# A change to a kernel

A Trainium2 kernel in Tile for eight cores. Each change is traced through the code before it is run; then its result is given, and at the end why.

## The inputs

From the reference program:

~~~python
kernel_name = 'mk_seq_postln_d1_jaxref_r8_15bff9'
_drawn_inputs = setup_float32
def setup_float32(seed: int=0):
    np.random.seed(seed)
    _w = jnp.asarray
    def _L0_attn_setup():
        import jax, jax.numpy as jnp
        import numpy as np
        B, S, E, H = (2, 256, 128, 16)
        D = E // H
        key = jax.random.key(0)
        k1, k2, k3 = jax.random.split(key, 3)
        x = jax.random.normal(k1, (B, S, E), dtype=jnp.float32)
        lim_qkv = np.sqrt(6.0 / (E + 3 * E)).astype(np.float32)
        lim_out = np.sqrt(6.0 / (E + E)).astype(np.float32)
        w_qkv = jax.random.uniform(k2, (E, 3 * E), jnp.float32, -lim_qkv, lim_qkv)
        w_out = jax.random.uniform(k3, (E, E), jnp.float32, -lim_out, lim_out)
        return {'x': x, 'w_qkv': w_qkv, 'w_out': w_out}
    _L0_attn_in = _L0_attn_setup()
    def _L0_ffn_setup():
        import jax, jax.numpy as jnp
        import numpy as np
        B, S = (4, 256)
        D_MODEL, D_FF, N_EXPERTS, TOP_K = (128, 512, 8, 2)
        T = B * S
        CAPACITY_FACTOR, MIN_CAP = (1.25, 4)
        CAP = max(int(CAPACITY_FACTOR * (T * TOP_K / N_EXPERTS)), MIN_CAP)
        key = jax.random.key(0)
        ks = jax.random.split(key, 6)
        def w(k, shape, fan):
            return jax.random.normal(k, shape, jnp.float32) * fan ** (-0.5)
        return {'x': jax.random.normal(ks[0], (B, S, D_MODEL), jnp.float32), 'Wr': w(ks[1], (D_MODEL, N_EXPERTS), D_MODEL), 'W1': w(ks[2], (N_EXPERTS, D_MODEL, D_FF), D_MODEL), 'b1': jnp.zeros((N_EXPERTS, D_FF), jnp.float32), 'W2': w(ks[3], (N_EXPERTS, D_FF, D_MODEL), D_FF), 'b2': jnp.zeros((N_EXPERTS, D_MODEL), jnp.float32), 'fw1': w(ks[4], (D_MODEL, D_FF), D_MODEL), 'fb1': jnp.zeros((D_FF,), jnp.float32), 'fw2': w(ks[5], (D_FF, D_MODEL), D_FF), 'fb2': jnp.zeros((D_MODEL,), jnp.float32)}
    _L0_ffn_in = _L0_ffn_setup()
    _d = {'L0_attn_x': _L0_attn_in['x'], 'L0_attn_w_qkv': _L0_attn_in['w_qkv'], 'L0_attn_w_out': _L0_attn_in['w_out'], 'L0_ffn_Wr': _L0_ffn_in['Wr'], 'L0_ffn_W1': _L0_ffn_in['W1'], 'L0_ffn_b1': _L0_ffn_in['b1'], 'L0_ffn_W2': _L0_ffn_in['W2'], 'L0_ffn_b2': _L0_ffn_in['b2'], 'L0_ffn_fw1': _L0_ffn_in['fw1'], 'L0_ffn_fb1': _L0_ffn_in['fb1'], 'L0_ffn_fw2': _L0_ffn_in['fw2'], 'L0_ffn_fb2': _L0_ffn_in['fb2']}
    _x0 = _d['L0_attn_x']
    _d['L0_attn_x'] = jax.random.normal(jax.random.fold_in(jax.random.key(0), 1), (16, 512, 128), dtype=_x0.dtype)
    del _x0
    return _d
def setup_float32(seed=0):
    import zlib
    import numpy as np
    out = dict(_drawn_inputs(seed))
    spreads = {'L0_ffn_b1': (0.0, 0.46),
     'L0_ffn_b2': (0.0, 0.316),
     'L0_ffn_fb1': (0.0, 0.1),
     'L0_ffn_fb2': (0.0, 0.1)}
    factors = {}
    for name, (base, spread) in spreads.items():
        noise = np.random.default_rng([zlib.crc32(name.encode()), seed]).standard_normal(out[name].shape)
        drawn = base * np.exp(spread * noise) if base else spread * noise
        out[name] = jnp.asarray(drawn.astype(out[name].dtype))
    for name, factor in factors.items():
        out[name] = (out[name] * factor).astype(out[name].dtype)
    return out
def setup_inputs():
    return {k: jnp.asarray(v).astype(jnp.bfloat16) for k, v in setup_float32(0).items()}
~~~

## The kernel

This version passes the check below.

~~~python
import numpy as np
import ml_dtypes
from concourse import bass, mybir
from concourse.libnrt import (
    TRN2_NUM_CORES_PER_NODE,
    PhysicalAddress,
    get_dma_mask_from_physical,
    logical_to_physical_core_id,
)
F32 = mybir.dt.float32
BF = mybir.dt.bfloat16
I32 = mybir.dt.int32
ACTF = mybir.ActivationFunctionType
OP = mybir.AluOpType
AX = mybir.AxisListType
POOL = mybir.EngineType.Pool
H, D, E, S, F = 16, 8, 128, 512, 512
GROUPS = [list(range(8))]
def input_shard_spec():
    return {}
CAP = 320
NS = 324
BIG = 16384.0
CBW, CFW = 768 + NS + 128, 20
PW = 545
KEEP = 96
SAFE = 64.0
BURST = 8
FORCE_OFF = False
SCALE = float(1.0 / np.sqrt(np.float32(8.0)))
def _consts():
    ident = np.eye(128)
    onesw = np.zeros((128, 4, 32))
    for i in range(4):
        onesw[:, i, 8 * i : 8 * i + 8] = 1.0
    kk, mm = np.meshgrid(np.arange(128), np.arange(128), indexing="ij")
    after = (kk > mm).astype(float)
    before = (kk < mm).astype(float)
    iota = np.broadcast_to(np.arange(NS) - 160.0, (128, NS))
    cb = np.concatenate(
        [ident, onesw.reshape(128, 128), after, before, BIG * ident, np.ones((128, 128)), iota, (kk // 8 == mm // 8)], axis=1
    ).astype(ml_dtypes.bfloat16)
    p = np.arange(128)
    cf = np.zeros((128, 20), np.float32)
    for i in range(4):
        cf[:, i] = ((p % 32) // 8 == i)
    cf[:, 4:12] = np.arange(8)
    cf[:, 12:20] = 384.0 * np.arange(8) - BIG - 1.0
    return cb, cf
def slow_path(nc, tc, ins, out, cb_d, cf_d):
    x_d = ins["L0_attn_x"]
    with tc.sbuf_pool(name="s_c", bufs=1) as cp, tc.sbuf_pool(name="s_w", bufs=2) as wk, tc.psum_pool(
        name="s_p", bufs=1
    ) as pm, tc.psum_pool(name="s_q", bufs=2) as pq:
        def const(shape, dtype, name, src):
            t = cp.tile(shape, dtype, name="s_" + name)
            nc.sync.dma_start(out=t[:], in_=src)
            return t
        cb = const([128, CBW], BF, "cb", cb_d[:, :])
        cf = const([128, CFW], F32, "cf", cf_d[:, :])
        wqkv = const([128, 384], BF, "wqkv", ins["L0_attn_w_qkv"][:, :])
        wo = const([128, 128], BF, "wo", ins["L0_attn_w_out"][:, :])
        wr = const([128, 8], BF, "wr", ins["L0_ffn_Wr"][:, :])
        w1 = cp.tile([128, 9, 512], BF, name="s_w1")
        w2 = cp.tile([128, 9, 4, 128], BF, name="s_w2")
        b1 = cp.tile([128, 9, 4], BF, name="s_b1")
        b2 = cp.tile([1, 9, 128], BF, name="s_b2")
        for e in range(9):
            a, b_, c_, d_ = (
                (ins["L0_ffn_W1"][e, :, :], ins["L0_ffn_b1"][e, :], ins["L0_ffn_W2"][e, :, :], ins["L0_ffn_b2"][e, :])
                if e < 8
                else (ins["L0_ffn_fw1"][:, :], ins["L0_ffn_fb1"][:], ins["L0_ffn_fw2"][:, :], ins["L0_ffn_fb2"][:])
            )
            nc.sync.dma_start(out=w1[:, e, :], in_=a)
            nc.sync.dma_start(out=b1[:, e, :], in_=b_.rearrange("(c p) -> p c", p=128))
            nc.sync.dma_start(out=w2[:, e, :, :], in_=c_.rearrange("(c p) d -> p c d", p=128))
            nc.sync.dma_start(out=b2[:, e, :], in_=d_.rearrange("(o d) -> o d", o=1))
        b1f = cp.tile([128, 9, 4], F32, name="s_b1f")
        nc.vector.tensor_copy(b1f[:], b1[:])
        ident, before, ones, bigid = cb[:, 0:128], cb[:, 384:512], cb[:, 640:768], cb[:, 512:640]
        ones_row = cb[0:1, 640:768]
        cs = cp.tile([128, 8], F32, name="s_cs")
        csp = pm.tile([128, 8], F32, tag="s_small", name="s_csp")
        nc.tensor.matmul(csp[:], ones, wr[:], start=True, stop=True)
        nc.vector.tensor_copy(cs[:], csp[:])
        wop = pm.tile([128, 128], BF, tag="s_tr", name="s_wop")
        nc.tensor.transpose(wop[:], wo[:], ident)
        woT = cp.tile([128, 128], BF, name="s_woT")
        nc.vector.tensor_copy(woT[:], wop[:])
        wwp = pm.tile([128, 8], F32, tag="s_small", name="s_wwp")
        nc.tensor.matmul(wwp[:], woT[:], wr[:], start=True, stop=True)
        wowr = cp.tile([128, 8], BF, name="s_wowr")
        nc.vector.tensor_copy(wowr[:], wwp[:])
        carry = cp.tile([128, 8], F32, name="s_carry")
        nc.vector.memset(carry[:], 0.0)
        xT = cp.tile([128, 512], BF, name="s_xT")
        kT = cp.tile([128, 512], BF, name="s_kT")
        V = cp.tile([128, 4, 128], BF, name="s_V")
        def norm(z, o):
            st = wk.tile([128, 6], F32, tag="s_st", name="s_st")
            mv = wk.tile([128, 2], F32, tag="s_mv", name="s_mv")
            rs = wk.tile([128, 1], F32, tag="s_rs", name="s_rs")
            nc.vector.bn_stats(st[:], z)
            nc.vector.bn_aggr(mv[:], st[:])
            nc.vector.tensor_scalar(rs[:], mv[:, 1:2], 1e-5, None, op0=OP.add)
            nc.scalar.activation(rs[:], rs[:], ACTF.Sqrt)
            nc.vector.reciprocal(rs[:], rs[:])
            nc.vector.tensor_scalar(o, z, mv[:, 0:1], rs[:], op0=OP.subtract, op1=OP.mult)
            return mv, rs
        with tc.For_i(0, 16, 1) as b:
            xb = wk.tile([128, 4, 128], BF, tag="s_xb", name="s_xb")
            nc.sync.dma_start(out=xb[:], in_=x_d[bass.ds(b, 1), :, :].rearrange("o (c p) e -> p (o c) e", p=128))
            tp = pq.tile([128, 4, 128], BF, tag="s_t4", name="s_xtp")
            for c in range(4):
                nc.tensor.transpose(tp[:, c, :], xb[:, c, :], ident)
            nc.vector.tensor_copy(xT[:], tp[:].rearrange("p c d -> p (c d)"))
            kp = pq.tile([128, 512], F32, tag="s_big", name="s_kp")
            nc.tensor.matmul(kp[:], wqkv[:, 128:256], xT[:], start=True, stop=True)
            nc.vector.tensor_copy(kT[:], kp[:])
            vp = pq.tile([128, 4, 128], F32, tag="s_big", name="s_vp")
            for c in range(4):
                nc.tensor.matmul(vp[:, c, :], xT[:, c * 128 : (c + 1) * 128], wqkv[:, 256:384], start=True, stop=True)
            nc.vector.tensor_copy(V[:], vp[:])
            with tc.For_i(0, 4, 1) as q:
                rows = bass.ds(q * 128, 128)
                xq = wk.tile([128, 128], BF, tag="s_xq", name="s_xq")
                nc.sync.dma_start(out=xq[:], in_=x_d[bass.ds(b, 1), rows, :].rearrange("o p e -> p (o e)"))
                tr = pm.tile([128, 128], BF, tag="s_tr", name="s_xqp")
                nc.tensor.transpose(tr[:], xq[:], ident)
                xqT = wk.tile([128, 128], BF, tag="s_xqT", name="s_xqT")
                nc.vector.tensor_copy(xqT[:], tr[:])
                qp = pm.tile([128, 128], F32, tag="s_acc", name="s_qp")
                nc.tensor.matmul(qp[:], wqkv[:, 0:128], xqT[:], start=True, stop=True)
                qm = wk.tile([128, 4, 128], BF, tag="s_qm", name="s_qm")
                for i in range(4):
                    nc.vector.tensor_scalar(qm[:, i, :], qp[:], cf[:, i : i + 1], None, op0=OP.mult)
                on = wk.tile([128, 128], BF, tag="s_on", name="s_on")
                for h in range(16):
                    g, i = h // 4, h % 4
                    sc = pq.tile([128, 512], F32, tag="s_big", name="s_sc")
                    nc.tensor.matmul(
                        sc[:], qm[32 * g : 32 * g + 32, i, :], kT[32 * g : 32 * g + 32, :], start=True, stop=True
                    )
                    mx = wk.tile([128, 1], F32, tag="s_mx", name="s_mx")
                    nc.vector.tensor_reduce(mx[:], sc[:], axis=AX.X, op=OP.max)
                    nc.vector.tensor_scalar(mx[:], mx[:], -SCALE, None, op0=OP.mult)
                    p = wk.tile([128, 4, 128], BF, tag="s_pr", name="s_pr")
                    sm = wk.tile([128, 1], F32, tag="s_sm", name="s_sm")
                    nc.scalar.activation(
                        p[:].rearrange("p c t -> p (c t)"), sc[:], ACTF.Exp, bias=mx[:], scale=SCALE, accum_out=sm[:]
                    )
                    nc.vector.reciprocal(sm[:], sm[:])
                    tp2 = pq.tile([128, 4, 128], BF, tag="s_t4", name="s_ptp")
                    for c in range(4):
                        nc.tensor.transpose(tp2[:, c, :], p[:, c, :], ident)
                    pT = wk.tile([128, 4, 128], BF, tag="s_pT", name="s_pT")
                    nc.vector.tensor_copy(pT[:], tp2[:])
                    av = pm.tile([128, 8], F32, tag="s_small", name="s_av")
                    for c in range(4):
                        nc.tensor.matmul(av[:], pT[:, c, :], V[:, c, 8 * h : 8 * h + 8], start=c == 0, stop=c == 3)
                    nc.vector.tensor_scalar(on[:, 8 * h : 8 * h + 8], av[:], sm[:], None, op0=OP.mult)
                tr2 = pm.tile([128, 128], BF, tag="s_tr", name="s_onp")
                nc.tensor.transpose(tr2[:], on[:], ident)
                onT = wk.tile([128, 128], BF, tag="s_onT", name="s_onT")
                nc.vector.tensor_copy(onT[:], tr2[:])
                z = pm.tile([128, 128], F32, tag="s_acc", name="s_z")
                nc.tensor.matmul(z[:], xqT[:], ident, start=True, stop=False)
                nc.tensor.matmul(z[:], onT[:], wo[:], start=False, stop=True)
                x1 = wk.tile([128, 128], BF, tag="s_x1", name="s_x1")
                mv, rs = norm(z[:], x1[:])
                lg = pm.tile([128, 8], F32, tag="s_small", name="s_lg")
                nc.tensor.matmul(lg[:], xqT[:], wr[:], start=True, stop=False)
                nc.tensor.matmul(lg[:], onT[:], wowr[:], start=False, stop=True)
                L = wk.tile([128, 8], F32, tag="s_L", name="s_L")
                t8 = wk.tile([128, 8], F32, tag="s_t8", name="s_t8")
                nc.vector.tensor_scalar(t8[:], cs[:], mv[:, 0:1], None, op0=OP.mult)
                nc.vector.tensor_tensor(L[:], lg[:], t8[:], op=OP.subtract)
                nc.vector.tensor_scalar(L[:], L[:], rs[:], None, op0=OP.mult)
                m8 = wk.tile([128, 8], F32, tag="s_m8", name="s_m8")
                i8 = wk.tile([128, 8], mybir.dt.uint32, tag="s_i8", name="s_i8")
                i8f = wk.tile([128, 8], F32, tag="s_i8f", name="s_i8f")
                nc.vector.max(m8[:], L[:])
                nc.vector.max_index(i8[:], m8[:], L[:])
                nc.vector.tensor_copy(i8f[:], i8[:])
                ex = wk.tile([128, 8], F32, tag="s_ex", name="s_ex")
                nc.vector.tensor_scalar(t8[:], m8[:], m8[:, 0:1], None, op0=OP.subtract)
                Z = wk.tile([128, 2], F32, tag="s_Z", name="s_Z")
                nc.scalar.activation(ex[:], t8[:], ACTF.Exp, accum_out=Z[:, 0:1])
                nc.vector.tensor_tensor(Z[:, 1:2], ex[:, 0:1], ex[:, 1:2], op=OP.add)
                nc.vector.tensor_scalar(Z[:, 0:1], Z[:, 0:1], 1e-9, None, op0=OP.mult)
                nc.vector.tensor_tensor(Z[:, 0:1], Z[:, 0:1], Z[:, 1:2], op=OP.max)
                nc.vector.reciprocal(Z[:, 0:1], Z[:, 0:1])
                nc.vector.tensor_scalar(ex[:], ex[:], Z[:, 0:1], None, op0=OP.mult)
                oh = wk.tile([128, 2, 8], F32, tag="s_oh", name="s_oh")
                W = wk.tile([128, 9], F32, tag="s_W", name="s_W")
                for u in range(2):
                    nc.vector.tensor_scalar(oh[:, u, :], cf[:, 4:12], i8f[:, u : u + 1], None, op0=OP.is_equal)
                A = wk.tile([128, 8], BF, tag="s_A", name="s_A")
                nc.vector.tensor_tensor(A[:], oh[:, 0, :], oh[:, 1, :], op=OP.add)
                nc.vector.tensor_scalar(W[:, 0:8], oh[:, 0, :], ex[:, 0:1], None, op0=OP.mult)
                nc.vector.scalar_tensor_tensor(W[:, 0:8], oh[:, 1, :], ex[:, 1:2], W[:, 0:8], op0=OP.mult, op1=OP.add)
                nfb = wk.tile([128, 1], F32, tag="s_nfb", name="s_nfb")
                nc.vector.memset(nfb[:], 1.0)
                for e in range(8):
                    E_ = wk.tile([128, 1], BF, tag="s_E", name="s_E")
                    nc.vector.tensor_tensor(E_[:], A[:, e : e + 1], nfb[:], op=OP.mult)
                    rk = pm.tile([128, 2], F32, tag="s_small", name="s_rk")
                    nc.tensor.matmul(rk[:, 0:1], bigid, E_[:], start=True, stop=False)
                    nc.tensor.matmul(rk[:, 0:1], before, E_[:], start=False, stop=False)
                    nc.tensor.matmul(rk[:, 0:1], ident, E_[:], start=False, stop=True)
                    nc.tensor.matmul(rk[:, 1:2], ones, E_[:], start=True, stop=True)
                    le = wk.tile([128, 1], F32, tag="s_le", name="s_le")
                    nc.vector.tensor_scalar(
                        le[:], rk[:, 0:1], carry[:, e : e + 1], BIG + CAP, op0=OP.add, op1=OP.is_le
                    )
                    nc.vector.tensor_tensor(nfb[:], nfb[:], le[:], op=OP.mult)
                    nc.vector.tensor_tensor(carry[:, e : e + 1], carry[:, e : e + 1], rk[:, 1:2], op=OP.add)
                nc.vector.tensor_scalar(W[:, 0:8], W[:, 0:8], nfb[:], None, op0=OP.mult)
                nc.vector.tensor_scalar(W[:, 8:9], nfb[:], -1.0, 1.0, op0=OP.mult, op1=OP.add)
                tr3 = pm.tile([128, 128], BF, tag="s_tr", name="s_x1p")
                nc.tensor.transpose(tr3[:], x1[:], ident)
                x1T = wk.tile([128, 128], BF, tag="s_x1T", name="s_x1T")
                nc.vector.tensor_copy(x1T[:], tr3[:])
                acc = wk.tile([128, 128], F32, tag="s_accs", name="s_accs")
                nc.vector.tensor_copy(acc[:], x1[:])
                for e in range(9):
                    hp = pq.tile([128, 4, 128], F32, tag="s_big", name="s_hp")
                    hT = wk.tile([128, 4, 128], BF, tag="s_hT", name="s_hT")
                    for f in range(4):
                        nc.tensor.matmul(hp[:, f, :], w1[:, e, f * 128 : (f + 1) * 128], x1T[:], start=True, stop=True)
                        nc.scalar.activation(hT[:, f, :], hp[:, f, :], ACTF.Gelu, bias=b1f[:, e, f : f + 1])
                    yp = pm.tile([128, 128], F32, tag="s_acc", name="s_yp")
                    nc.tensor.matmul(yp[:], ones_row, b2[:, e, :], start=True, stop=False)
                    for f in range(4):
                        nc.tensor.matmul(yp[:], hT[:, f, :], w2[:, e, f, :], start=False, stop=f == 3)
                    nc.vector.scalar_tensor_tensor(
                        acc[:], yp[:], W[:, e : e + 1], acc[:], op0=OP.mult, op1=OP.add
                    )
                o = wk.tile([128, 128], BF, tag="s_o", name="s_o")
                norm(acc[:], o[:])
                nc.sync.dma_start(out=out[bass.ds(b, 1), rows, :].rearrange("o p e -> p (o e)"), in_=o[:])
def kernel(tc, ins, outs):
    nc = tc.nc
    out = outs[0]
    cb_np, cf_np = _consts()
    cb_d = nc.inline_tensor(cb_np, name="cb")
    cf_d = nc.inline_tensor(cf_np, name="cf")
    table = nc.dram_tensor("ytable", (1024, 384), BF)
    with tc.sbuf_pool(name="flag", bufs=1) as fp:
        flag = fp.tile([1, 1], I32, name="flag")
        with tc.manual_schedule(engines={mybir.EngineType.Activation, mybir.EngineType.PE}):
            fast_path(nc, tc, ins, out, cb_d, cf_d, table, flag)
        if not FORCE_OFF:
            go = nc.values_load(flag[:], min_val=0, max_val=1)
            with tc.If(go > 0):
                slow_path(nc, tc, ins, out, cb_d, cf_d)
def bc(ap, axis, n):
    dims = [tuple(d) for d in ap.ap]
    dims.insert(axis, (0, n))
    return bass.AP(ap.tensor, ap.offset, dims)
def to_rank0(arm):
    first = arm.logical - arm.logical % 8
    phys = [logical_to_physical_core_id(first + r, arm.node_id_4, trn_type="TRN2") for r in range(8)]
    return PhysicalAddress.from_phys(phys[0]).pnc, [get_dma_mask_from_physical(s, phys[0]) for s in phys]
def fast_path(nc, tc, ins, out, cb_d, cf_d, table, flag):
    with tc.sbuf_pool(name="const", bufs=1) as cp, tc.sbuf_pool(name="sm", bufs=3) as sm, tc.sbuf_pool(
        name="work", bufs=2
    ) as wk, tc.sbuf_pool(name="pp", bufs=5) as pp, tc.psum_pool(name="sc", bufs=2) as scp, tc.psum_pool(
        name="av", bufs=2
    ) as avp, tc.psum_pool(name="ms", bufs=2) as msp:
        evT = cp.tile([36, 8, 128], BF, name="evT")
        every = cp.tile([128, 8, 512], BF, name="every")
        gath = [cp.tile([128, 8, 512], BF, name=f"gath{b}") for b in range(2)]
        with tc.collective(
            replica_groups=GROUPS, shared_outs=[evT[:], every[:], table[:, :], gath[0][:], gath[1][:]], sems=7
        ) as cc:
            run(nc, tc, ins, out, cb_d, cf_d, table, flag, cp, sm, wk, pp, scp, avp, msp, cc, evT, every, gath)
def run(nc, tc, ins, out, cb_d, cf_d, table, flag, cp, sm, wk, pp, scp, avp, msp, cc, evT, every, gath):
    pid = nc.sync.partition_id()
    x_sb = [cp.tile([128, 4, 128], BF, name=f"x{b}") for b in range(2)]
    nc.sync.dma_start(
        out=x_sb[0][:], in_=ins["L0_attn_x"][bass.ds(pid, 1), :, :].rearrange("o (p c) e -> p (o c) e", c=4)
    )
    cb = cp.tile([128, CBW], BF, name="cbt")
    nc.scalar.dma_start(out=cb[:, 0:256], in_=cb_d[:, 0:256])
    wqkv = cp.tile([128, 384], BF, name="wqkv")
    nc.scalar.dma_start(out=wqkv[:], in_=ins["L0_attn_w_qkv"][:, :])
    cf = cp.tile([128, CFW], F32, name="cft")
    nc.scalar.dma_start(out=cf[:], in_=cf_d[:, :])
    def load(shape, name, src):
        t = cp.tile(shape, BF, name=name)
        nc.sync.dma_start(out=t[:], in_=src)
        return t
    nc.sync.dma_start(
        out=x_sb[1][:], in_=ins["L0_attn_x"][bass.ds(pid + 8, 1), :, :].rearrange("o (p c) e -> p (o c) e", c=4)
    )
    nc.sync.dma_start(out=cb[:, 256:CBW], in_=cb_d[:, 256:CBW])
    wo = cp.tile([128, 128], BF, name="wo")
    for c in range(4):
        rows = ins["L0_attn_w_out"][:, :].rearrange(
            "(g1 g0 i1 i0 d) m -> g0 i0 g1 i1 d m", g1=2, g0=2, i1=2, i0=2
        )[c // 2, c % 2]
        for g1 in range(2):
            nc.sync.dma_start(out=wo[32 * c + 16 * g1 : 32 * c + 16 * g1 + 16, :], in_=rows[g1])
    wr = load([128, 8], "wr", ins["L0_ffn_Wr"][:, :])
    fw1 = load([128, 512], "fw1", ins["L0_ffn_fw1"][:, :])
    fw2 = load([128, 4, 128], "fw2", ins["L0_ffn_fw2"][:, :].rearrange("(c p) d -> p c d", p=128))
    fb1 = load([128, 4], "fb1", ins["L0_ffn_fb1"][:].rearrange("(c p) -> p c", p=128))
    fb2 = load([1, 128], "fb2", ins["L0_ffn_fb2"][:].rearrange("(o d) -> o d", o=1))
    own = bass.ds(pid, 1)
    W1 = load([128, 512], "W1", ins["L0_ffn_W1"][own, :, :].rearrange("o p f -> p (o f)"))
    W2 = load([128, 4, 128], "W2", ins["L0_ffn_W2"][own, :, :].rearrange("o (c p) d -> p (o c) d", p=128))
    b1 = load([128, 4], "b1", ins["L0_ffn_b1"][own, :].rearrange("o (c p) -> p (o c)", p=128))
    b2 = load([1, 128], "b2", ins["L0_ffn_b2"][own, :])
    pidv = nc.vector.partition_id()
    ident = cb[:, 0:128]
    onesw = cb[:, 128:256].rearrange("p (i c) -> p i c", i=4)
    after, before, bigid = cb[:, 256:384], cb[:, 384:512], cb[:, 512:640]
    ones = cb[:, 640:768]
    ones_row = cb[0:1, 640:768]
    iota = cb[:, 768 : 768 + NS]
    hsum = cb[:, 768 + NS : 896 + NS]
    eidx, ebase = cf[:, 4:12], cf[:, 12:20]
    wsrc = cp.tile([128, 512], BF, name="wsrc")
    nc.vector.memset(wsrc[:], 0.0)
    zw = cp.tile([128, 32], BF, name="zw")
    nc.vector.memset(zw[:], 0.0)
    zw = zw[:]
    vw = []
    for b in range(2):
        t = cp.tile([128, 4, 512], BF, name=f"vw{b}")
        nc.gpsimd.memset(t[:], 0.0)
        vw.append(t)
    heads = {}
    def head(b):
        ps = msp.tile([128, 512], BF, tag="ms", name=f"xtp{b}")
        for c in range(4):
            nc.tensor.transpose(ps[:, c * 128 : (c + 1) * 128], x_sb[b][:, c, :], ident)
        xT = cp.tile([128, 512], BF, name=f"xT{b}")
        nc.vector.tensor_copy(xT[:], ps[:])
        yield 1
        psk = msp.tile([128, 512], F32, tag="ms", name=f"kp{b}")
        nc.tensor.matmul(psk[:], wqkv[:, 128:256], xT[:], start=True, stop=True)
        psq = msp.tile([128, 512], F32, tag="ms", name=f"qp{b}")
        nc.tensor.matmul(psq[:], wqkv[:, 0:128], xT[:], start=True, stop=True)
        kT = cp.tile([128, 512], BF, name=f"kT{b}")
        if b == 0:
            nc.scalar.copy(kT[:], psk[:])
        else:
            nc.vector.tensor_copy(kT[:], psk[:])
        yield 2
        qT = cp.tile([128, 512], BF, name=f"qT{b}")
        nc.vector.tensor_copy(qT[:], psq[:])
        qm = cp.tile([128, 4, 512], BF, name=f"qm{b}")
        for i in range(4):
            nc.vector.tensor_scalar(qm[:, i, :], qT[:], cf[:, i : i + 1], None, op0=OP.mult)
        psv = msp.tile([128, 4, 2, 64], F32, tag="ms", name=f"vp{b}")
        wv = wqkv[:, 256:384].rearrange("k (g1 g0 i1 x) -> k g1 i1 g0 x", g1=2, g0=2, i1=2)
        for c in range(4):
            for g1 in range(2):
                nc.tensor.matmul(
                    psv[:, c, g1, :], xT[:, c * 128 : (c + 1) * 128], wv[:, g1], start=True, stop=True
                )
        for c in range(4):
            v = vw[b][:, c, :]
            va = bass.AP(v.tensor, v.offset, [v.ap[0], (136, 4), (32, 4), (1, 8)])
            nc.vector.tensor_copy(va, psv[:, c, :, :].rearrange("p g (m k d) -> p (g m) k d", m=2, d=8))
        ab = sm.tile([128, 2], F32, tag="ab", name="ab")
        nc.vector.tensor_reduce(ab[:, 0:1], qT[:], axis=AX.X, op=OP.max, apply_absolute_value=True)
        nc.vector.tensor_reduce(ab[:, 1:2], kT[:], axis=AX.X, op=OP.max, apply_absolute_value=True)
        nc.vector.tensor_tensor(bnd[:, b : b + 1], ab[:, 0:1], ab[:, 1:2], op=OP.mult)
        heads[b] = (xT, kT, qm)
    bnd = cp.tile([128, 2], F32, name="bnd")
    state = {"pend": [], "n": 0}
    class Unit:
        def __init__(self, b, c0, c1):
            self.b, self.c0, self.c1 = b, c0, c1
            self.n = (c1 - c0) * 128
            k = 256 // self.n
            self.steps = [
                (n, tuple(range(m, m + k)), t) for n in range(2) for m in range(0, 2, k) for t in range(4)
            ]
            self.ab = None
    def scores(u, step):
        xT, kT, qm = heads[u.b]
        n, ms, t = step
        dst = scp.tile([128, 2, 512], F32, tag="sc", name="sc")
        for g0 in range(2):
            r = slice(32 * (2 * n + g0), 32 * (2 * n + g0) + 32)
            nc.tensor.matmul(
                dst[:, g0, :], kT[r, t * 128 : (t + 1) * 128],
                qm[r, 2 * ms[0] : 2 * ms[-1] + 2, u.c0 * 128 : u.c1 * 128],
                start=True, stop=True,
            )
        p = pp.tile([128, 2, 512], BF, tag="p", name="p")
        nc.scalar.activation(p[:], dst[:], ACTF.Exp, scale=SCALE)
        return p
    def values(u, step, p):
        n, ms, t = step
        if u.ab is None:
            u.ab = avp.tile([128, 512], F32, tag="ab", name="ab")
        A, B = u.ab[:, 0 : u.n], u.ab[:, 256 : 256 + u.n]
        if not (n == 0 and 0 in ms and t == 0):
            nc.tensor.matmul(A[0:32, 0:KEEP], zw, p[:, 0, 0:KEEP], start=False, stop=False)
        for w in range(2):
            for m in ms:
                q = 2 * n + m
                first, last = (q == 0 and t == 0), (q == 3 and t == 3)
                for c in range(4):
                    j = 2 * (m - ms[0]) + c % 2
                    src = p[:, c // 2, j * u.n : (j + 1) * u.n]
                    if w == 0:
                        nc.tensor.matmul(
                            A[32 * c : 32 * c + 32, :], vw[u.b][:, t, q * 128 + c * 32 : q * 128 + c * 32 + 32], src,
                            start=first, stop=False,
                        )
                    else:
                        nc.tensor.matmul(
                            B[32 * c : 32 * c + 32, :], onesw[:, q, :], src, start=False, stop=last
                        )
    tasks = []
    def spawn(gen, delay=0):
        tasks.append([state["n"] + delay, gen])
    def run_due(every_one=False):
        for task in list(tasks):
            while task in tasks and (every_one or task[0] <= state["n"]):
                d = next(task[1], None)
                if d is None:
                    tasks.remove(task)
                else:
                    task[0] = state["n"] + d
                    if every_one:
                        break
    def attend(u, hooks=()):
        for k, step in enumerate(u.steps):
            for at, fn in hooks:
                if at == k:
                    fn()
            p = scores(u, step)
            state["n"] += 1
            if state["n"] < 6:
                nc.tensor.matmul(warm[:], wsrc[:, 0:128], wsrc[:], start=True, stop=True)
            flush(1)
            state["pend"].append((u, step, p))
            run_due()
    def flush(left=0):
        while len(state["pend"]) > left:
            values(*state["pend"].pop(0))
    def rsqrt(o, var):
        shp = list(var.shape)
        v = sm.tile(shp, F32, tag="rv", name="rv")
        y = sm.tile(shp, F32, tag="ry", name="ry")
        t = sm.tile(shp, F32, tag="rt", name="rt")
        nc.vector.tensor_scalar(v[:], var, 1e-5, None, op0=OP.add)
        nc.vector.tensor_scalar(y[:].bitcast(I32), v[:].bitcast(I32), 1, None, op0=OP.arith_shift_right)
        nc.vector.tensor_scalar(
            y[:].bitcast(I32), y[:].bitcast(I32), -1.0, float(0x5F3759DF), op0=OP.mult, op1=OP.add
        )
        for it in range(2):
            nc.vector.tensor_tensor(t[:], y[:], y[:], op=OP.mult)
            nc.vector.scalar_tensor_tensor(t[:], t[:], -0.5, v[:], op0=OP.mult, op1=OP.mult)
            nc.vector.scalar_tensor_tensor(o if it == 1 else y[:], t[:], 1.5, y[:], op0=OP.add, op1=OP.mult)
    def stats(z, mv):
        st = sm.tile([128, 4, 6], F32, tag="st", name="st")
        for c in range(z.shape[1]):
            nc.vector.bn_stats(st[:, c, :], z[:, c, :])
        for c in range(z.shape[1]):
            nc.vector.bn_aggr(mv[:, c, :], st[:, c, :])
    def scale(z, o, mv, rs):
        for c in range(z.shape[1]):
            nc.vector.tensor_scalar(
                o[:, c, :], z[:, c, :], mv[:, c, 0:1], rs[:, c : c + 1], op0=OP.subtract, op1=OP.mult
            )
    mv1 = [cp.tile([128, 4, 2], F32, name=f"mv{b}") for b in range(2)]
    rs1 = [cp.tile([128, 4], F32, name=f"rs{b}") for b in range(2)]
    x1 = [cp.tile([128, 4, 128], BF, name=f"x1_{b}") for b in range(2)]
    x1T = [cp.tile([128, 512], BF, name=f"x1T{b}") for b in range(2)]
    lgs = cp.tile([128, 4, 8], F32, name="lgs")
    marks36 = cp.tile([128, 36], BF, name="marks36")
    oh = [cp.tile([128, 4, 8], F32, name=f"oh{u}") for u in range(2)]
    w12 = cp.tile([128, 4, 2], F32, name="w12")
    m8 = cp.tile([128, 4, 8], F32, name="m8")
    mk = cp.tile([128, 8, 36], BF, name="mk")
    done = set()
    def post1(u):
        b, n, c0, c1 = u.b, u.n, u.c0, u.c1
        cols = slice(c0 * 128, c1 * 128)
        xT = heads[b][0]
        R = wk.tile([128, 256], F32, tag="R", name="R")
        nc.vector.reciprocal(R[:, 0:n], u.ab[:, 256 : 256 + n])
        On = wk.tile([128, 256], BF, tag="On", name="On")
        nc.vector.tensor_tensor(On[:, 0:n], u.ab[:, 0:n], R[:, 0:n], op=OP.mult)
        yield 3
        z = msp.tile([128, 4, 128], F32, tag="ms", name="z")
        for c in range(c0, c1):
            o = On[:, (c - c0) * 128 : (c - c0 + 1) * 128]
            nc.tensor.matmul(z[:, c - c0, :], xT[:, c * 128 : (c + 1) * 128], ident, start=True, stop=False)
            nc.tensor.matmul(z[:, c - c0, :], o, wo[:], start=False, stop=True)
            if b == 0:
                l = z[:, 2, (c - c0) * 8 : (c - c0) * 8 + 8]
                nc.tensor.matmul(l, xT[:, c * 128 : (c + 1) * 128], wr[:], start=True, stop=False)
                nc.tensor.matmul(l, o, wowr[:], start=False, stop=True)
        zz = z[:, 0 : c1 - c0, :]
        mv, rs = mv1[b][:, c0:c1, :], rs1[b][:, c0:c1]
        stats(zz, mv)
        if b == 0:
            k = c1 - c0
            L = sm.tile([128, 4, 8], F32, tag="L", name="L")
            L = L[:, 0:k, :]
            nc.vector.tensor_tensor(L, bc(mv[:, :, 0], 2, 8), bc(cs[:], 1, k), op=OP.mult)
            nc.vector.tensor_tensor(
                lgs[:, c0:c1, :], z[:, 2, 0 : 8 * k].rearrange("p (c e) -> p c e", e=8), L, op=OP.subtract
            )
            i8 = sm.tile([128, 4, 8], mybir.dt.uint32, tag="i8", name="i8")
            i8f = sm.tile([128, 4, 8], F32, tag="i8f", name="i8f")
            for c in range(k):
                nc.vector.max(m8[:, c0 + c, :], lgs[:, c0 + c, :])
            for c in range(k):
                nc.vector.max_index(i8[:, c, :], m8[:, c0 + c, :], lgs[:, c0 + c, :])
            nc.vector.tensor_copy(i8f[:, 0:k, :], i8[:, 0:k, :])
            for j in range(2):
                nc.vector.tensor_tensor(
                    oh[j][:, c0:c1, :], bc(eidx, 1, k), bc(i8f[:, 0:k, j], 2, 8), op=OP.is_equal
                )
            nc.vector.tensor_tensor(
                marks36[:, 8 * c0 : 8 * c1].rearrange("p (c e) -> p c e", e=8),
                oh[0][:, c0:c1, :], oh[1][:, c0:c1, :], op=OP.add,
            )
            if c1 == 4:
                spawn(share_marks(), 5)
        rsqrt(rs, mv[:, :, 1])
        scale(zz, x1[b][:, c0:c1, :], mv, rs)
        if b == 0 and c1 == 4:
            cc.remote_dma_broadcast_einops(
                every[:], x1[0][:].rearrange("p c d -> p (c d)"), remote_sem=cc.sems[4], repeat="R p f -> S p R f"
            )
        yield 5 if b else 8
        ps = msp.tile([128, 512], BF, tag="ms", name="x1tp")
        for c in range(c0, c1):
            nc.tensor.transpose(ps[:, (c - c0) * 128 : (c - c0 + 1) * 128], x1[b][:, c, :], ident)
        nc.vector.tensor_copy(x1T[b][:, cols], ps[:, 0:n])
        if b == 0 and c1 == 4:
            spawn(weights(), 0)
    def share_marks():
        tp = msp.tile([36, 128], BF, tag="ms", name="mkT")
        nc.tensor.transpose(tp[:], marks36[:], ident)
        mkT = cp.tile([36, 128], BF, name="mkTs")
        nc.vector.tensor_copy(mkT[:], tp[:])
        cc.remote_dma_broadcast_einops(evT[:], mkT[:], remote_sem=cc.sems[5], repeat="R p f -> S p R f")
        cc.wait_inc(cc.sems[5], 16, acquire=[evT[:]])
        yield 6
        ps = msp.tile([128, 8, 36], BF, tag="ms", name="mkps")
        for r in range(8):
            nc.tensor.transpose(ps[:, r, :], evT[:, r, :], ident[0:36, 0:36])
        nc.vector.tensor_copy(mk[:], ps[:])
        yield 1
        spawn(route())
    def weights():
        dl = cp.tile([128, 4, 8], F32, name="dl")
        nc.vector.tensor_tensor(dl[:], m8[:], bc(m8[:, :, 0], 2, 8), op=OP.subtract)
        nc.vector.tensor_tensor(dl[:], dl[:], bc(rs1[0][:], 2, 8), op=OP.mult)
        yield 2
        ex = cp.tile([128, 4, 8], F32, name="ex")
        nc.scalar.activation(ex[:], dl[:], ACTF.Exp)
        Z = cp.tile([128, 4], F32, name="Z")
        nc.vector.tensor_reduce(Z[:], ex[:], axis=AX.X, op=OP.add)
        s2 = cp.tile([128, 4], F32, name="s2")
        nc.vector.tensor_tensor(s2[:], ex[:, :, 0], ex[:, :, 1], op=OP.add)
        nc.vector.scalar_tensor_tensor(s2[:], Z[:], 1e-9, s2[:], op0=OP.mult, op1=OP.max)
        nc.vector.reciprocal(s2[:], s2[:])
        nc.vector.tensor_tensor(w12[:], ex[:, :, 0:2], bc(s2[:], 2, 2), op=OP.mult)
    NJ = 32
    RK = cp.tile([128, 8, NJ], F32, name="RK")
    nfb = cp.tile([128, NJ], F32, name="nfb")
    Tp = cp.tile([128, 8, NJ + 1], BF, name="Tp")
    zero = cp.tile([128, NJ], F32, name="zero")
    AN = cp.tile([128, 2, NJ], BF, name="AN")
    def route():
        def marks(e):
            return mk[:, :, 0:32].rearrange("p r (c e) -> p r c e", e=8)[:, :, :, e]
        thr = BIG + CAP
        for e in range(8):
            E_ = AN[:, e % 2, :]
            if e == 0:
                nc.vector.tensor_copy(E_.rearrange("p (r c) -> p r c", c=4), marks(0))
            T = Tp[:, e, :]
            nc.vector.tensor_tensor_scan(T[:, 1 : NJ + 1], E_, zero[:], 0.0, op0=OP.add, op1=OP.add)
            if e == 0:
                yield 1
            rk = msp.tile([128, NJ], F32, tag="ms", name="rk")
            nc.tensor.matmul(rk[:], bigid, E_, start=True, stop=False)
            nc.tensor.matmul(rk[:], after, bc(T[:, 0:NJ:4], 2, 4), start=False, stop=False)
            nc.tensor.matmul(rk[:], before, bc(T[:, 4 : NJ + 1 : 4], 2, 4), start=False, stop=False)
            nc.tensor.matmul(rk[:], ident, T[:, 1 : NJ + 1], start=False, stop=True)
            if e < 7:
                nxt = AN[:, (e + 1) % 2, :]
                tmp = sm.tile([128, NJ], BF, tag="ant", name="ant")
                nc.vector.tensor_tensor(
                    tmp[:].rearrange("p (r c) -> p r c", c=4), marks(e + 1),
                    nfb[:].rearrange("p (r c) -> p r c", c=4), op=OP.mult,
                )
                nc.vector.scalar_tensor_tensor(nxt, rk[:], thr, tmp[:], op0=OP.is_le, op1=OP.mult)
            nc.vector.scalar_tensor_tensor(nfb[:], rk[:], thr, nfb[:], op0=OP.is_le, op1=OP.mult)
            nc.vector.tensor_copy(RK[:, e, :], rk[:])
            yield 1
        sv = cp.tile([128, NJ], F32, name="sv")
        nc.vector.tensor_scalar(
            sv[:], RK[:, bass.ds(pidv, 1), :].rearrange("p o j -> p (o j)"), -(BIG + 161.0), None, op0=OP.add
        )
        cc.wait_inc(cc.sems[4], 16, acquire=[every[:]])
        spawn(expert_in(sv), 1)
        gather_index()
    xeT = cp.tile([128, NS], BF, name="xeT")
    def expert_in(sv):
        xe = msp.tile([128, NS], F32, tag="ms", name="xe")
        for j in range(NJ):
            r, c = j // 4, j % 4
            o = wk.tile([128, NS], BF, tag="onehot", name="onehot", bufs=6)
            nc.vector.tensor_scalar(o[:], iota, sv[:, j : j + 1], None, op0=OP.is_equal)
            nc.tensor.matmul(xe[:], every[:, r, c * 128 : (c + 1) * 128], o[:], start=j == 0, stop=j == NJ - 1)
            if j % 4 == 3 and j < NJ - 1:
                yield 1
        nc.vector.tensor_copy(xeT[:], xe[:])
        check_flag()
        done.add("expert_in")
    def check_flag():
        tot = msp.tile([128, 8], F32, tag="ms", name="tot")
        nc.tensor.matmul(tot[:], ones, Tp[:, :, NJ], start=True, stop=True)
        room = sm.tile([128, 8], F32, tag="room", name="room")
        cnt = sm.tile([128, 2], F32, tag="cnt", name="cnt")
        nc.vector.tensor_scalar(room[:], tot[:], float(CAP), 0.0, op0=OP.is_lt, op1=OP.add, accum_out=cnt[:, 0:1])
        nc.vector.tensor_reduce(cnt[:, 1:2], mk[:, :, 32], axis=AX.X, op=OP.add)
        nc.vector.tensor_scalar(cnt[:, 0:1], cnt[:, 0:1], 1.5, None, op0=OP.is_gt)
        nc.vector.tensor_tensor(cnt[:, 0:1], cnt[:, 0:1], cnt[:, 1:2], op=OP.add)
        nc.vector.tensor_scalar(flag[:], cnt[0:1, 0:1], 0.5, None, op0=OP.is_gt)
    Y = cp.tile([128, 3, 128], BF, name="Y")
    hTe = cp.tile([128, 4, NS], BF, name="hTe")
    hTs = [cp.tile([128, 4, 512], BF, name=f"hT{b}") for b in range(2)]
    def expert_ffn1():
        for f in range(4):
            hp = msp.tile([128, NS], F32, tag="ms", name="hpe")
            nc.tensor.matmul(hp[:], W1[:, f * 128 : (f + 1) * 128], xeT[:], start=True, stop=True)
            nc.scalar.activation(hTe[:, f, :], hp[:], ACTF.Gelu, bias=b1f[:, f : f + 1])
    def expert_ffn2():
        yp = msp.tile([128, 3, 128], F32, tag="ms", name="yp")
        n = NS // 3
        for u in range(3):
            nc.tensor.matmul(yp[0:n, u, :], ones_row[:, 0:n], b2[:], start=True, stop=False)
            for f in range(4):
                nc.tensor.matmul(yp[0:n, u, :], hTe[:, f, u::3], W2[:, f, :], start=False, stop=f == 3)
        nc.vector.tensor_copy(Y[0:n], yp[0:n])
        cc.remote_dma_broadcast_einops(
            table[:, :], Y[:].rearrange("p u d -> p (u d)"), remote_sem=cc.sems[6], repeat="R p f -> S (R p) f"
        )
        cc.wait_inc(cc.sems[6], 16, acquire=[table[:, :]])
    wn = cp.tile([128, 4, 2], F32, name="wn")
    fbo = cp.tile([128, 4], F32, name="fbo")
    gi = [cp.tile([128, 4], mybir.dt.uint32, name=f"gi{u}") for u in range(2)]
    yg = [cp.tile([128, 4, 128], BF, name=f"yg{u}") for u in range(2)]
    def gather_index():
        nfbo = cp.tile([128, 4], F32, name="nfbo")
        nc.vector.tensor_copy(
            nfbo[:], nfb[:].rearrange("p (r c) -> p r c", c=4)[:, bass.ds(pidv, 1), :].rearrange("p o c -> p (o c)")
        )
        rko = cp.tile([128, 8, 4], F32, name="rko")
        nc.vector.tensor_copy(
            rko[:],
            RK[:].rearrange("p e (r c) -> p e r c", c=4)[:, :, bass.ds(pidv, 1), :].rearrange("p e o c -> p e (o c)"),
        )
        nc.vector.tensor_tensor(rko[:], rko[:], bc(ebase, 2, 4), op=OP.add)
        for u in range(2):
            g = cp.tile([128, 4, 8], F32, name=f"g{u}")
            nc.vector.tensor_tensor(g[:], oh[u][:], rko[:].rearrange("p e c -> p c e"), op=OP.mult)
            gs = cp.tile([128, 4], F32, name=f"gs{u}")
            nc.vector.tensor_reduce(gs[:], g[:], axis=AX.X, op=OP.add)
            nc.vector.tensor_tensor(gi[u][:], gs[:], nfbo[:], op=OP.mult)
        nc.vector.tensor_tensor(wn[:], w12[:], bc(nfbo[:], 2, 2), op=OP.mult)
        nc.vector.tensor_scalar(fbo[:], nfbo[:], -1.0, 1.0, op0=OP.mult, op1=OP.add)
    def gather_rows():
        for c in range(4):
            for u in range(2):
                nc.gpsimd.indirect_dma_start(
                    out=yg[u][:, c, :], out_offset=None,
                    in_=table[:, :].rearrange("r (u d) -> (r u) d", d=128),
                    in_offset=bass.IndirectOffsetOnAxis(ap=gi[u][:, c : c + 1], axis=0),
                )
    def ffn1(b, c0, c1):
        n = (c1 - c0) * 128
        for f in range(4):
            hp = msp.tile([128, 512], F32, tag="ms", name="hp")
            nc.tensor.matmul(
                hp[:, 0:n], fw1[:, f * 128 : (f + 1) * 128], x1T[b][:, c0 * 128 : c1 * 128], start=True, stop=True
            )
            nc.scalar.activation(
                hTs[b][:, f, c0 * 128 : c1 * 128], hp[:, 0:n], ACTF.Gelu, bias=fb1f[:, f : f + 1]
            )
    def ffn2(b, c0, c1, with_x1):
        z2 = msp.tile([128, 4, 128], F32, tag="ms", name="z2")
        for c in range(c0, c1):
            d = z2[:, c - c0, :]
            cs_ = slice(c * 128, (c + 1) * 128)
            if with_x1:
                nc.tensor.matmul(d, x1T[b][:, cs_], ident, start=True, stop=False)
            nc.tensor.matmul(d, ones_row, fb2[:], start=not with_x1, stop=False)
            for f in range(4):
                nc.tensor.matmul(d, hTs[b][:, f, cs_], fw2[:, f, :], start=False, stop=f == 3)
        return z2[:, 0 : c1 - c0, :]
    os_ = [cp.tile([128, 4, 128], BF, name=f"o{b}") for b in range(2)]
    def norm2(z, b, c0, c1):
        mv = sm.tile([128, 4, 2], F32, tag="mv2", name="mv2")
        rs = sm.tile([128, 4], F32, tag="rs2", name="rs2")
        mv, rs = mv[:, 0 : c1 - c0, :], rs[:, 0 : c1 - c0]
        stats(z, mv)
        rsqrt(rs, mv[:, :, 1])
        scale(z, os_[b][:, c0:c1, :], mv, rs)
    def send(k, b, c0, c1):
        for arm in tc.SwitchCoreId([POOL]):
            r = arm.logical % 8
            pnc, masks = to_rank0(arm)
            cc.remote_dma(
                gath[b][:, r, c0 * 128 : c1 * 128], os_[b][:, c0:c1, :].rearrange("p c d -> p (c d)"),
                remote_sem=cc.sems[k], pid=pnc, routing_id=arm.pa.rid, dma_engine_mask=masks[r],
            )
            if r == 0:
                cc.wait_inc(
                    cc.sems[k], sum(m.bit_count() for m in masks), acquire=[gath[b][:, :, c0 * 128 : c1 * 128]]
                )
    def store(b, c0, c1):
        for arm in tc.SwitchCoreId([mybir.EngineType.SP]):
            if arm.logical % 8 == 0:
                nc.sync.dma_start(
                    out=out[8 * b : 8 * b + 8, :, :].rearrange("r (p c) e -> p r c e", c=4)[:, :, c0:c1, :],
                    in_=gath[b][:, :, c0 * 128 : c1 * 128].rearrange("p r (c e) -> p r c e", e=128),
                )
    nc.vector.memset(nfb[:], 1.0)
    nc.vector.memset(zero[:], 0.0)
    nc.vector.memset(Tp[:], 0.0)
    nc.vector.memset(Y[:], 0.0)
    nc.vector.memset(marks36[:], 0.0)
    cs = cp.tile([128, 8], F32, name="cs")
    wowr = cp.tile([128, 8], BF, name="wowr")
    fb1f = cp.tile([128, 4], F32, name="fb1f")
    b1f = cp.tile([128, 4], F32, name="b1f")
    def router_consts():
        wop = msp.tile([128, 128], BF, tag="ms", name="wop")
        nc.tensor.transpose(wop[:], wo[:], ident)
        woT = cp.tile([128, 128], BF, name="woT")
        nc.vector.tensor_copy(woT[:], wop[:])
        yield 1
        rp = msp.tile([128, 16], F32, tag="ms", name="rp")
        nc.tensor.matmul(rp[:, 0:8], ones, wr[:], start=True, stop=True)
        nc.tensor.matmul(rp[:, 8:16], woT[:], wr[:], start=True, stop=True)
        nc.vector.tensor_copy(cs[:], rp[:, 0:8])
        nc.vector.tensor_copy(wowr[:], rp[:, 8:16])
        nc.vector.tensor_copy(fb1f[:], fb1[:])
        nc.vector.tensor_copy(b1f[:], b1[:])
    def flag_own():
        hb = cp.tile([128, 2], BF, name="hb")
        nc.vector.tensor_scalar(hb[:], bnd[:], SCALE, None, op0=OP.mult)
        yield 1
        bp = msp.tile([128, 2], F32, tag="ms", name="bp")
        nc.tensor.matmul(bp[:], hsum, hb[:], start=True, stop=True)
        big = cp.tile([128, 2], BF, name="big")
        nc.vector.tensor_scalar(big[:], bp[:], SAFE, None, op0=OP.is_gt)
        yield 1
        bp2 = msp.tile([128, 2], F32, tag="ms", name="bp2")
        nc.tensor.matmul(bp2[:], ones, big[:], start=True, stop=True)
        nc.vector.tensor_reduce(marks36[:, 32:33], bp2[:], axis=AX.X, op=OP.max)
    warm = avp.tile([128, 512], F32, tag="ab", name="warm")
    for _ in range(13):
        nc.tensor.matmul(warm[:], wsrc[:, 0:128], wsrc[:], start=True, stop=True)
    U = [Unit(0, 0, 2), Unit(0, 2, 4), Unit(1, 0, 2), Unit(1, 2, 4)]
    for _ in head(0):
        nc.tensor.matmul(warm[:], wsrc[:, 0:128], wsrc[:], start=True, stop=True)
    attend(U[0], [(2, lambda: spawn(router_consts())), (5, lambda: spawn(head(1)))])
    attend(U[1], [(2, lambda: spawn(post1(U[0]))), (8, lambda: spawn(flag_own()))])
    attend(U[2], [(2, lambda: spawn(post1(U[1])))])
    def burst():
        while "expert_in" not in done:
            run_due(True)
        expert_ffn1()
        ffn1(0, 0, 4)
        expert_ffn2()
        gather_rows()
    attend(U[3], [(2, lambda: spawn(post1(U[2]))), (BURST, burst)])
    flush()
    spawn(post1(U[3]))
    run_due(True)
    zp = ffn2(0, 0, 4, False)
    z2 = cp.tile([128, 4, 128], F32, name="z2s")
    for c in range(4):
        nc.vector.scalar_tensor_tensor(
            z2[:, c, :], zp[:, c, :], fbo[:, c : c + 1], x1[0][:, c, :], op0=OP.mult, op1=OP.add
        )
    ffn1(1, 0, 2)
    run_due(True)
    zz = ffn2(1, 0, 2, True)
    norm2(zz, 1, 0, 2)
    send(1, 1, 0, 2)
    store(1, 0, 2)
    while tasks:
        run_due(True)
    ffn1(1, 2, 4)
    for c in range(4):
        for u in range(2):
            nc.vector.scalar_tensor_tensor(
                z2[:, c, :], yg[u][:, c, :], wn[:, c, u : u + 1], z2[:, c, :], op0=OP.mult, op1=OP.add
            )
    norm2(z2[:], 0, 0, 4)
    send(0, 0, 0, 4)
    store(0, 0, 4)
    zz = ffn2(1, 2, 4, True)
    norm2(zz, 1, 2, 4)
    send(2, 1, 2, 4)
    store(1, 2, 4)
~~~

## The check

Each version is built for the chip and then run in the instruction-level simulator with its race detector on. The run must end, and the outputs must be finite and agree with the reference within bounds. A version can fail by a data race, a semaphore race, a deadlock, NaN or inf, wrong values, a read of memory that it has not written, or a refusal by the build. The simulator fills memory that was never written with NaN and refuses most reads of bytes that still belong to an earlier tile. Tile gives a tile its slot at its first write; tiles of one tag take their slots in the order in which the code first writes them, while other ready work may be reordered; a deadlock over slots is found when the kernel is built.

## Change 1, to the kernel above

~~~diff
--- before.py
+++ after.py
@@ -25,7 +25,7 @@
 PW = 545
 KEEP = 96
 SAFE = 64.0
-BURST = 8
+BURST = 13
 FORCE_OFF = False
 SCALE = float(1.0 / np.sqrt(np.float32(8.0)))
 def _consts():
@@ -487,10 +487,11 @@
         cols = slice(c0 * 128, c1 * 128)
         xT = heads[b][0]
         R = wk.tile([128, 256], F32, tag="R", name="R")
-        nc.vector.reciprocal(R[:, 0:n], u.ab[:, 256 : 256 + n])
         On = wk.tile([128, 256], BF, tag="On", name="On")
-        nc.vector.tensor_tensor(On[:, 0:n], u.ab[:, 0:n], R[:, 0:n], op=OP.mult)
-        yield 3
+        for o in range(0, n, 128):
+            nc.vector.reciprocal(R[:, o : o + 128], u.ab[:, 256 + o : 384 + o])
+            nc.vector.tensor_tensor(On[:, o : o + 128], u.ab[:, o : o + 128], R[:, o : o + 128], op=OP.mult)
+        yield 2
         z = msp.tile([128, 4, 128], F32, tag="ms", name="z")
         for c in range(c0, c1):
             o = On[:, (c - c0) * 128 : (c - c0 + 1) * 128]
@@ -527,13 +528,9 @@
                 oh[0][:, c0:c1, :], oh[1][:, c0:c1, :], op=OP.add,
             )
             if c1 == 4:
-                spawn(share_marks(), 5)
+                spawn(share_marks(), 3)
         rsqrt(rs, mv[:, :, 1])
         scale(zz, x1[b][:, c0:c1, :], mv, rs)
-        if b == 0 and c1 == 4:
-            cc.remote_dma_broadcast_einops(
-                every[:], x1[0][:].rearrange("p c d -> p (c d)"), remote_sem=cc.sems[4], repeat="R p f -> S p R f"
-            )
         yield 5 if b else 8
         ps = msp.tile([128, 512], BF, tag="ms", name="x1tp")
         for c in range(c0, c1):
@@ -547,8 +544,11 @@
         mkT = cp.tile([36, 128], BF, name="mkTs")
         nc.vector.tensor_copy(mkT[:], tp[:])
         cc.remote_dma_broadcast_einops(evT[:], mkT[:], remote_sem=cc.sems[5], repeat="R p f -> S p R f")
+        cc.remote_dma_broadcast_einops(
+            every[:], x1[0][:].rearrange("p c d -> p (c d)"), remote_sem=cc.sems[4], repeat="R p f -> S p R f"
+        )
         cc.wait_inc(cc.sems[5], 16, acquire=[evT[:]])
-        yield 6
+        yield 3
         ps = msp.tile([128, 8, 36], BF, tag="ms", name="mkps")
         for r in range(8):
             nc.tensor.transpose(ps[:, r, :], evT[:, r, :], ident[0:36, 0:36])
@@ -579,12 +579,20 @@
         def marks(e):
             return mk[:, :, 0:32].rearrange("p r (c e) -> p r c e", e=8)[:, :, :, e]
         thr = BIG + CAP
+        nc.vector.tensor_copy(AN[:, 0, :].rearrange("p (r c) -> p r c", c=4), marks(0))
         for e in range(8):
             E_ = AN[:, e % 2, :]
-            if e == 0:
-                nc.vector.tensor_copy(E_.rearrange("p (r c) -> p r c", c=4), marks(0))
             T = Tp[:, e, :]
             nc.vector.tensor_tensor_scan(T[:, 1 : NJ + 1], E_, zero[:], 0.0, op0=OP.add, op1=OP.add)
+            if e > 0:
+                nc.vector.scalar_tensor_tensor(nfb[:], rk[:], thr, nfb[:], op0=OP.is_le, op1=OP.mult)
+                nc.vector.tensor_copy(RK[:, e - 1, :], rk[:])
+            if e < 7:
+                tmp = sm.tile([128, NJ], BF, tag="ant", name="ant")
+                nc.vector.tensor_tensor(
+                    tmp[:].rearrange("p (r c) -> p r c", c=4), marks(e + 1),
+                    nfb[:].rearrange("p (r c) -> p r c", c=4), op=OP.mult,
+                )
             if e == 0:
                 yield 1
             rk = msp.tile([128, NJ], F32, tag="ms", name="rk")
@@ -593,23 +601,16 @@
             nc.tensor.matmul(rk[:], before, bc(T[:, 4 : NJ + 1 : 4], 2, 4), start=False, stop=False)
             nc.tensor.matmul(rk[:], ident, T[:, 1 : NJ + 1], start=False, stop=True)
             if e < 7:
-                nxt = AN[:, (e + 1) % 2, :]
-                tmp = sm.tile([128, NJ], BF, tag="ant", name="ant")
-                nc.vector.tensor_tensor(
-                    tmp[:].rearrange("p (r c) -> p r c", c=4), marks(e + 1),
-                    nfb[:].rearrange("p (r c) -> p r c", c=4), op=OP.mult,
-                )
-                nc.vector.scalar_tensor_tensor(nxt, rk[:], thr, tmp[:], op0=OP.is_le, op1=OP.mult)
-            nc.vector.scalar_tensor_tensor(nfb[:], rk[:], thr, nfb[:], op0=OP.is_le, op1=OP.mult)
-            nc.vector.tensor_copy(RK[:, e, :], rk[:])
-            yield 1
+                nc.vector.scalar_tensor_tensor(AN[:, (e + 1) % 2, :], rk[:], thr, tmp[:], op0=OP.is_le, op1=OP.mult)
+                yield 1
+        nc.vector.tensor_copy(RK[:, 7, :], rk[:])
         sv = cp.tile([128, NJ], F32, name="sv")
         nc.vector.tensor_scalar(
             sv[:], RK[:, bass.ds(pidv, 1), :].rearrange("p o j -> p (o j)"), -(BIG + 161.0), None, op0=OP.add
         )
         cc.wait_inc(cc.sems[4], 16, acquire=[every[:]])
         spawn(expert_in(sv), 1)
-        gather_index()
+        nc.vector.scalar_tensor_tensor(nfb[:], rk[:], thr, nfb[:], op0=OP.is_le, op1=OP.mult)
     xeT = cp.tile([128, NS], BF, name="xeT")
     def expert_in(sv):
         xe = msp.tile([128, NS], F32, tag="ms", name="xe")
@@ -618,9 +619,10 @@
             o = wk.tile([128, NS], BF, tag="onehot", name="onehot", bufs=6)
             nc.vector.tensor_scalar(o[:], iota, sv[:, j : j + 1], None, op0=OP.is_equal)
             nc.tensor.matmul(xe[:], every[:, r, c * 128 : (c + 1) * 128], o[:], start=j == 0, stop=j == NJ - 1)
-            if j % 4 == 3 and j < NJ - 1:
+            if j % 5 == 4 and j < NJ - 1:
                 yield 1
         nc.vector.tensor_copy(xeT[:], xe[:])
+        gather_index()
         check_flag()
         done.add("expert_in")
     def check_flag():
@@ -782,7 +784,9 @@
         ffn1(0, 0, 4)
         expert_ffn2()
         gather_rows()
-    attend(U[3], [(2, lambda: spawn(post1(U[2]))), (BURST, burst)])
+    attend(U[3], [(BURST, burst)])
+    spawn(post1(U[2]))
+    run_due(True)
     flush()
     spawn(post1(U[3]))
     run_due(True)
~~~

### Trace

1. The hunks, in order.
 - `BURST` goes from 8 to 13: the burst hook in `attend(U[3])` fires later.
 - `post1` head: reciprocal and multiply are split into 128-column halves of `R`, `On` and `u.ab`; `yield 3` becomes `yield 2`.
 - `spawn(share_marks(), 5)` becomes 3. The broadcast of `every` (sems[4]) leaves `post1`.
 - `share_marks`: that broadcast now follows the `evT` one (sems[5]) and precedes its wait; `yield 6` becomes 3.
 - `route`: the updates of `nfb`, `RK` and `tmp` lag one trip, so `rk` (tag "ms", 2 slots) is read across a yield. `gather_index()` leaves.
 - `expert_in`: yields every 5 trips, then calls `gather_index()`.
 - Tail: `post1(U[2])` is spawned after `attend(U[3])`, with one `run_due(True)`.

2. Split head of `post1`. For n=256, o takes 0 and 128. Denominators are `u.ab[:, 256:384]` and `u.ab[:, 384:512]`; numerators are 0:128 and 128:256. All 256 columns of `R` and `On` are covered. The multiply has one PSUM input (`u.ab`) and one SBUF input, within VectorE's limit of one tensor input from PSUM. The integer `o` is rebound later as a slice of `On`, after its last use. Legal and equal in value.

3. Clock of the tasks. A unit has n=256, k=1, hence 2·2·4 = 16 steps. U[1] covers state n = 17..32, U[2] 33..48, U[3] 49..64. `post1(U[1])` is spawned at n=34: head at 35, z part at 37, where `share_marks` is set for 40, and third part at 45. `share_marks` runs at 40, 43 and 44. `route` starts at 45.

4. Moved broadcast: is `x1[0]` complete at n=40? `scale(zz, x1[b][:, c0:c1, :], mv, rs)` writes chunks 0..1 at n=21 and chunks 2..3 at n=37. Both are emitted before the broadcast, so Tile orders the source read after them. The semaphores differ, sems[4] and sems[5], each with a single wait of 16. The `every` send stands before `cc.wait_inc(cc.sems[5], 16, ...)`, so no core withholds it while waiting for marks. `marks36[:, 32:33]` is written by `flag_own` at n=27, before the transpose at 40.

5. `route`, first trips. At e=0 `AN[:, 0]` is copied, scanned, and `tmp` = marks(1)·nfb with nfb = 1; `rk` is not read. After the yield rk0 is formed and `AN[:, 1]` = (rk0 ≤ thr)·tmp. At e=1 `nfb` takes rk0, `RK[:, 0]` is stored, `tmp` = marks(2)·nfb, then rk1. Middle trip e=4: `nfb` takes rk3, `tmp` = marks(5)·nfb, then rk4 gates `AN[:, 1]`. This is the same product as before, where `tmp` used nfb updated through e−1. Last trip e=7: `nfb` takes rk6, rk7 is formed, `RK[:, 7]` is copied, and `nfb` takes rk7 after the spawn. `spawn` only appends, so that update is emitted before `expert_in` runs. All eight `RK` rows are filled before `sv`.

6. Does holding `rk` over a yield close a slot cycle in "ms"? The readers of rk(e−1) are VectorE instructions that need only rk(e−1), `nfb` and `RK`. The scan ahead of them in code needs `AN`, which comes from rk(e−1) and `tmp`. None needs a later "ms" tile, so a PE write waiting for the slot can be served. No cycle is found.

7. `expert_in`. `route` resumes at 46 for e=0 and reaches e=7 at n=53, so `expert_in` starts at 54. It yields after j=4, 9, 14, 19, 24, 29 and ends at n=60. The burst at k=13 sees n=61, so its `while "expert_in" not in done` loop makes no trip. `gather_index` reads `w12`, written by `weights` (spawned at 45, run at 46 and 48), and the final `nfb`. `gi` is ready before `gather_rows`. This part holds.

8. Accumulators of tag "ab", 2 slots: warm, U0, U1, U2, U3 alternate. U3 takes the slot of U1, whose readers are emitted at n=35. U2's slot stays held until the late `post1(U[2])`, but no sixth tile is asked for. The U2 sums are finished at k=1 of U[3], before the new spawn. No fault here.

9. Tail: how far has `post1(U[2])` advanced when its results are used? The generator has two yields: head, then `yield 2`; z, norm and `x1[1]`, then `yield 5 if b else 8`; last, the transposes and `nc.vector.tensor_copy(x1T[b][:, cols], ps[:, 0:n])`. With `every_one`, `run_due` does one `next` per task and breaks. Before the change the task was spawned at n=50 and ran at 51, 54 and 59, so all three parts finished inside `attend(U[3])`.

10. New order, by hand. `attend(U[3])` ends. `spawn(post1(U[2]))`, `run_due(True)`: U2 head only. `flush()`, `spawn(post1(U[3]))`, `run_due(True)`: U2 second part, U3 head. Then `zp = ffn2(0, 0, 4, False)` and the `z2` loop advance no task. Then `ffn1(1, 0, 2)` issues matmuls whose moving operand is `x1T[b][:, c0 * 128 : c1 * 128]`, that is `x1T[1][:, 0:256]`.

11. Has anything else written those bytes? `x1T` comes from `cp.tile([128, 512], BF, name=f"x1T{b}")` with no memset. Its only writer is the third part of `post1`; for b=1 that part runs at the earliest in the `run_due(True)` after `ffn1(1, 0, 2)`. PE is in a manual schedule, and Tile tracks dependencies in traced order, so the later copy becomes a write after this read, not its source. The columns are read unwritten on all eight cores and every schedule.

12. Weighing. Routing, broadcasts and slots hold. The certain fault is the read of `x1T[1][:, 0:256]` by `ffn1(1, 0, 2)`, one `run_due` too early. NaN in `hTs[1]` and the output would only follow from it. The forecast is a failure as a read of never-written memory.

Verdict before the run: it reads memory that it has not written, or goes out of bounds (chance of passing: 3 in 100).

### Result

The version read memory that it had not written, or went out of bounds.

~~~text
concourse.bass_interp.WorkerFailure: Worker process crashed during simulation: 1 (exit code 1), 2 (exit code 1), 3 (exit code 1), 4 (exit code 1), 5 (exit code 1), 6 (exit code 1), 7 (exit code 1), 8 (exit code 1)
Worker 1 raised RuntimeError: Attempt to read data for sbuf tensor x1T1_186 (id: 38) accessed memory that's uninitialized
(The other workers' errors are in this exception's `raised`, and on stderr.)
~~~

## Trying a fix

Steps 9 to 11 found this. The `x1T1` in worker 1's message is `x1T[1]`, whose columns 0:256 `ffn1(1, 0, 2)` reads. A repair has to supply the third part of `post1(U[2])` before that call; one more `run_due(True)` does so and keeps the late spawn.

~~~diff
--- before.py
+++ after.py
@@ -797,4 +797,5 @@
             z2[:, c, :], zp[:, c, :], fbo[:, c : c + 1], x1[0][:, c, :], op0=OP.mult, op1=OP.add
         )
+    run_due(True)
     ffn1(1, 0, 2)
     run_due(True)
~~~

The added round is the third for `post1(U[2])`, so its copy into `x1T[1]` precedes `ffn1(1, 0, 2)`. It also brings the second part of `post1(U[3])` forward. The new `ps` and `z` take "ms" slots only after the `z2` loop has read `zp`, so no slot cycle appears. The round after `ffn1(1, 0, 2)` finishes U3, before `ffn1(1, 2, 4)`. The remaining risk is a fault in the rearranged routing that the early stop hid. Chance of passing: 90 in 100.

The patched version passed the check.

The run confirms that `ffn1(1, 0, 2)` no longer reads unwritten columns; the patched version was not run on a chip. This is a cure. It gives up only tail order: U3's z matmuls now precede `ffn1(1, 0, 2)` on PE. By count, the round could also stand before `zp = ffn2(0, 0, 4, False)`. The forecast's "only after the `z2` loop has read `zp`" is false for `ps`: `zp` holds one of two slots, and `ps` can take the other once the U2 norm has read its `z`.

## Why change 1 failed

The rule that decides: Tile orders accesses as traced, and `run_due(True)` advances each task by one part and breaks. A copy sitting in a part not yet advanced is therefore traced after its reader and cannot be moved ahead of it.

In the first kernel the hook `(2, lambda: spawn(post1(U[2])))` put all three parts inside `attend(U[3])`.

A chip would be harmed: by the code, the matmul consumes SBUF bytes that do not yet hold the transposed rows.

The trace in hindsight. The forecast was right, and by the real cause, in steps 10 and 11.

Step 9 is false in "ran at 51, 54 and 59". In the first kernel `burst` fires at n=56, with `route` only through e=4, and its `while "expert_in" not in done` loop forces the third part in its first pass, before n=59. Its conclusion, finished inside `attend(U[3])`, stands.

Step 4 is false in "so no core withholds it": the code order is not the reason. `cc.wait_inc` here executes nothing and holds no engine; this core's later reads and writes of `evT` wait.

Step 1 is false in that `tmp` lags one trip: only the updates of `nfb` and `RK` do. `tmp` for `marks(e + 1)` is still formed in trip e, now ahead of the `rk` matmuls, as step 5 has it.

Step 6 is false in "need only rk(e−1), `nfb` and `RK`": the instruction that writes `AN` in trip e−1 also reads rk(e−1), and it needs `tmp`. None of these needs a later "ms" tile, so the step's conclusion stands.

The patched version keeps the routing, split-head and broadcast changes and passes, which settles those doubts for the simulator.

To carry over. When a change moves the spawn of a multi-yield generator, count the `run_due` calls between the spawn and each reader of what any of its parts writes; with `every_one` each call advances one part only.
